# A change to a kernel

A Trainium2 kernel in raw Bass. Each change is traced through the code before it is run; then its result is given, and at the end why.

## The inputs

From the reference program:

~~~python
kernel_name = 'mk_conv_seq_d2_conv_nchw96_r2_b770cd'
~~~

The reference program's inputs, by name, type and shape:

~~~text
x: float32 [4, 48, 128, 128]
L0_conv_norm1_g: float32 [48]
L0_conv_norm1_b: float32 [48]
L0_conv_qkv_w: float32 [144, 48]
L0_conv_qkv_b: float32 [144]
L0_conv_rpb_table: float32 [225, 4]
L0_conv_proj_w: float32 [48, 48]
L0_conv_proj_b: float32 [48]
L0_conv_norm2_g: float32 [48]
L0_conv_norm2_b: float32 [48]
L0_conv_fc1_w: float32 [192, 48]
L0_conv_fc1_b: float32 [192]
L0_conv_fc2_w: float32 [48, 192]
L0_conv_fc2_b: float32 [48]
L0_conv_rel_idx: int32 [64, 64]
L1_conv_w1: float32 [288, 48]
L1_conv_g1: float32 [288]
L1_conv_b1: float32 [288]
L1_conv_m1: float32 [288]
L1_conv_v1: float32 [288]
L1_conv_wd: float32 [288, 1, 3, 3]
L1_conv_gd: float32 [288]
L1_conv_bd: float32 [288]
L1_conv_md: float32 [288]
L1_conv_vd: float32 [288]
L1_conv_w2: float32 [48, 288]
L1_conv_g2: float32 [48]
L1_conv_b2: float32 [48]
L1_conv_m2: float32 [48]
L1_conv_v2: float32 [48]
~~~

## The kernel

This version passes the check below. Parts that the changes do not touch are left out, as marked.

~~~python
from contextlib import ExitStack
import numpy as np
import concourse.bass as bass
from concourse import mybir
F32 = mybir.dt.float32
I32 = mybir.dt.int32
ALU = mybir.AluOpType
ACT = mybir.ActivationFunctionType
AX_X = mybir.AxisListType.X
P = 128
B, C, H, W = 4, 48, 128, 128
WS, NH = 8, 4
HD = C // NH
NT = WS * WS
EPS = 1e-5
ONE = 64
GW = 64
PAIRS = GW // (2 * WS)
TOK = PAIRS * 2 * NT
GROUPS = B * (H // WS) * (W // GW)
VB = 2 * 2 * HD
NB = 96
MID = 112
HID0 = 4 * C
HID1 = 288
PH, PW = 8, 8
PIN, POUT = (PH + 2) * (PW + 2), PH * PW
PC, PR = 8, 16
PATCHES = PC * PR
MROWS = 112
HALF = PC * PW
SC = HALF + 2
CH = 96
CHUNKS = HID1 // CH
TCH = 32
LOADS = CH // TCH
TAPROW = 32
HALVES = B * 2
STRIPS = GROUPS // 2
EXPANDS = PATCHES // 4
DEPTHS = CH // 4
# ... lines 42 to 49 left out
def prepare_tables(nc, d, block, scratch, psum, kb, kb_set):
    ctx = ExitStack()
    sb = lambda n, s, t=F32: ctx.enter_context(nc.sbuf_tensor(n, s, t))
    sem = lambda n: ctx.enter_context(nc.semaphore(n))
    ids = sb("ids", [P, NT * NT], I32)
    table, number = sb("table", [P, 2, NH]), sb("number", [P, 2])
# ... lines 56 to 58 left out
    eps = sb("eps_d", [P, 1])
# ... lines 60 to 68 left out
        sem(n) for n in ("hot", "looked_up", "b_copied", "b_stored", "kb_loaded"))
# ... lines 70 to 78 left out
    def _(pool):
# ... lines 80 to 84 left out
    def _(sp):
        for dst, src in ((ids[:, :], d["rel_idx"].partition_broadcast(P)), (number[:, :], d["number"])):
# ... lines 87 to 90 left out
        for t, rows in ((0, slice(0, P)), (1, slice(P, d["table"].shape[0]))):
# ... lines 92 to 99 left out
        for s in range(2):
            for h in range(NH):
                src = d["rel_bias"][h].rearrange("(n m) -> n m", m=NT)
# ... lines 103 to 115 left out
    def _(dve):
# ... lines 117 to 144 left out
    def _(act):
# ... lines 146 to 160 left out
    def _(pe):
        pe.wait_ge(table_loaded, 32)
        pe.wait_ge(hot, 2)
        for j in range(BLOCKS):
            for t in range(2):
                mm = nc.tensor.matmul(psum[0:NH, j, :], table[:, t, :], onehot[:, t, 512 * j:512 * j + 512],
# ... lines 167 to 171 left out
        for u in range(CHUNKS * NU):
# ... lines 173 to 175 left out
            for k in range(UNIT):
                mm = nc.tensor.matmul(psum[0:MROWS, u % 8, CH * k:CH * k + CH], places[:, j + k, 0:MROWS],
                                      taps[:, CH * c:CH * c + CH], start=True, stop=True)
            mm.then_inc(mat_ready, 1)
        pe.wait_ge(copied_a, NU // 2 * CHUNKS)
        pe.wait_ge(copied_v, NU // 2 * CHUNKS)
    return ctx, kb_loaded, mats_stored
def attention(nc, d):
    with ExitStack() as ctx:
        sb = lambda n, s, t=F32: ctx.enter_context(nc.sbuf_tensor(n, s, t))
        sem = lambda n: ctx.enter_context(nc.semaphore(n))
        ident = sb("ident", [P, P])
        headmask = sb("headmask", [P, NH])
        eps = sb("eps", [P, 1])
# ... lines 190 to 214 left out
        psum = ctx.enter_context(nc.psum_tensor("psum1", [P, 8, 512], F32))
# ... lines 216 to 222 left out
        w_loaded, fixed, w_bias, w_ready = sem("w_loaded"), sem("fixed"), sem("w_bias"), sem("w_ready")
        ident_put, lnrow_put = sem("ident_put"), sem("lnrow_put")
        x_loaded = [sem(f"x_loaded{s}") for s in range(2)]
        stored = [sem(f"mid_stored{s}") for s in range(2)]
        x_turned, x_copied, sum_done, cen_done, sq_done, var_done, ln_done, rstd_done, xn_done = (
            sem(n) for n in ("x_turned", "x_copied", "sum_done", "cen_done", "sq_done", "var_done", "ln_done",
                             "rstd_done", "xn_done"))
        xnT_ready, xnT_copied, qk_ready, q_copied, kb_done = (
            sem(n) for n in ("xnT_ready", "xnT_copied", "qk_ready", "q_copied", "kb_done"))
        v_ready, v_copied, s_ready, top_done, sub_done, exp_done = (
            sem(n) for n in ("v_ready", "v_copied", "s_ready", "top_done", "sub_done", "exp_done"))
        pT_ready, pT_copied, o_ready, den_done, rden_done, prob_done, oT_copied, y_ready, res_done = (
            sem(n) for n in ("pT_ready", "pT_copied", "o_ready", "den_done", "rden_done", "prob_done", "oT_copied",
                             "y_ready", "res_done"))
        sum2_done, cen2_done, sq2_done, var2_done, ln2_done, rstd2_done, mid_done = (
            sem(n) for n in ("sum2_done", "cen2_done", "sq2_done", "var2_done", "ln2_done", "rstd2_done", "mid_done"))
        HALF_G = PAIRS * NH // 2
        W_LOADS = 9
        W_FIXED, FIXED = 3, 18
        def has(g):
            return not isinstance(g, int) or 0 <= g < GROUPS
        def schedule(eng, step):
            for i in range(-4, 6):
                step(i, i % 2)
            with eng.Fori(6, GROUPS - 7, 2) as i:
                step(i, 0)
                step(i + 1, 1)
            for i in range(GROUPS - 6, GROUPS + 4):
                step(i, i % 2)
        block = ctx.enter_context(nc.Block(name="attention"))
        @block.gpsimd
        def _(pool):
            constants = [(t[...], 0.0) for t in (w_qk, w_v, w_o)]
# ... lines 256 to 263 left out
        def _(act):
            act.wait_ge(fixed, W_FIXED)
            for dst, src in ((ident[:, :], d["ident"]), (headmask[:, :], d["headmask"]), (qkv_w[:, :], d["qkv_wT"]),
# ... lines 267 to 269 left out
                act.dma_start(dst, src).then_inc(w_loaded, 16)
# ... lines 271 to 273 left out
        def _(dve):
# ... lines 275 to 277 left out
            for s in range(2):
                last = nc.vector.tensor_copy(qa[s][0:NT, :].rearrange("q (n t) -> q n t", n=2 * PAIRS),
                                             bc(ident[0:NT, 0:NT], 1, 2 * PAIRS))
            last.then_inc(ident_put, 1)
            nc.vector.tensor_scalar(w_qk[0:C, 0:C], qkv_w[:, 0:C], ln_g[:, 0:1], HD ** -0.5, ALU.mult, ALU.mult)\
                .then_inc(w_ready, 1)
            nc.vector.tensor_scalar(w_qk[0:C, ONE:ONE + C], qkv_w[:, C:2 * C], ln_g[:, 0:1], None, ALU.mult)\
                .then_inc(w_ready, 1)
            nc.vector.tensor_scalar(w_v[0:C, 0:C], qkv_w[:, 2 * C:3 * C], ln_g[:, 0:1], None, ALU.mult)\
                .then_inc(w_ready, 1)
            dve.wait_ge(w_bias, 1)
            nc.vector.tensor_tensor(lnrow[:, :], ps_x[0:1, 0:3 * C], qkv_b[:, :], ALU.add).then_inc(lnrow_put, 1)
            dve.wait_ge(lnrow_put, 1)
            one = slice(ONE, ONE + 1)
            nc.vector.tensor_scalar(w_qk[one, 0:C], lnrow[:, 0:C], HD ** -0.5, None, ALU.mult).then_inc(w_ready, 1)
            nc.vector.tensor_copy(w_qk[one, ONE:ONE + C], lnrow[:, C:2 * C]).then_inc(w_ready, 1)
            nc.vector.tensor_copy(w_v[one, 0:C], lnrow[:, 2 * C:3 * C]).then_inc(w_ready, 1)
        @block.tensor
        def _(pe):
# ... lines 297 to 301 left out
        def _(sp):
# ... lines 303 to 315 left out
        def _(pe):
            pe.wait_ge(w_ready, 6)
            pe.wait_ge(ident_put, 1)
            pe.wait_ge(fixed, FIXED)
            pe.wait_ge(kb_loaded, 16 * 2 * NH)
            def step(i, s):
                if isinstance(i, int):
                    for sem, g in ((v_copied, i), (x_copied, i + 3), (res_done, i - 3), (oT_copied, i - 2)):
                        if has(g):
                            pe.wait_ge(sem, g + 1)
                if has(i):
# ... lines 327 to 329 left out
                    for n in range(2 * PAIRS):
                        p, w = divmod(n, 2)
                        mm = nc.tensor.matmul(ps_s[NT * w:NT * w + NT, p // 2, 256 * (p % 2):256 * (p % 2) + 256],
                                              qa[s][:, NT * n:NT * n + NT], kb[s][:, n, :, :], start=True, stop=True)
                    mm.then_inc(s_ready, 1)
# ... lines 335 to 341 left out
                if has(i + 2):
                    for p in range(PAIRS):
                        mm = nc.tensor.transpose(ps_t[0:C, P * p:P * p + P], xn[s][:, p, :], ident[:, :])
                    mm.then_inc(xnT_ready, 1)
# ... lines 346 to 349 left out
                if has(i - 1):
                    wait(pe, pT_copied, 2 * i - 2)
                    for p in range(PAIRS):
                        if p % (PAIRS // 2) == 0:
                            pe.wait_ge(prob_done, 2 * i - 1 + p // (PAIRS // 2))
                        for h in range(2):
                            src = prob[1 - s][:, NH * p + 2 * h:NH * p + 2 * h + 2, :]
                            at = 256 * (p % 2) + P * h
                            mm = nc.tensor.transpose(ps_p[:, p // 2, at:at + P], src, ident[:, :])
                        if p % (PAIRS // 2) == 1:
                            mm.then_inc(pT_ready, 1)
                if has(i + 4):
                    for p in range(PAIRS):
                        mm = nc.tensor.transpose(ps_x[:, C * p:C * p + C], xs[s][:, P * p:P * p + P], ident[0:C, 0:C])
                    mm.then_inc(x_turned, 1)
                if has(i - 2):
                    pe.wait_ge(oT_copied, i - 1)
                    wait(pe, res_done, i - 2)
                    for p in range(PAIRS):
                        mm = nc.tensor.matmul(ps_y[:, C * p:C * p + NB], oT[:, P * p:P * p + P], w_o[:, :],
                                              start=True, stop=True)
                    mm.then_inc(y_ready, 1)
                if has(i - 1):
                    pe.wait_ge(pT_copied, 2 * i)
                    for p in range(PAIRS):
                        for w in range(2):
                            for h in range(2):
                                at = VB * (2 * p + h) + 2 * HD * w
                                tok = P * p + NT * w
                                mm = nc.tensor.matmul(ps_o[32 * h:32 * h + 2 * HD, tok:tok + NT], vb[1 - s][:, at:at + 2 * HD],
                                                      probT[:, p, h, NT * w:NT * w + NT], start=True, stop=True)
                    mm.then_inc(o_ready, 1)
                if has(i + 1):
                    if has(i + 4):
                        pe.wait_ge(x_copied, i + 5)
                    for p in range(PAIRS):
                        mm = nc.tensor.matmul(ps_x[:, C * p:C * p + NB], xnT[1 - s][:, P * p:P * p + P], w_v[:, :],
                                              start=True, stop=True)
                    mm.then_inc(v_ready, 1)
            schedule(pe, step)
        @block.vector
        def _(dve):
            def step(i, s):
                def total(k):
                    r = slice(HALF_G * k, HALF_G * (k + 1))
                    nc.vector.tensor_reduce(den[1 - s][:, r], prob[1 - s][:, r, :], AX_X, ALU.add).then_inc(den_done, 1)
# ... lines 396 to 412 left out
                if has(i - 3):
                    dve.wait_ge(res_done, i - 2)
                    nc.vector.tensor_reduce(sums2[1 - s][:, :], m, AX_X, ALU.add).then_inc(sum2_done, 1)
                if has(i - 1):
                    inverse(1)
                if has(i + 3):
                    dve.wait_ge(x_copied, i + 4)
                    x = xtok[:, bass.ds(i + 3, 1), :, :].rearrange("q g p c -> q (g p) c")
                    nc.vector.tensor_reduce(sums[1 - s][:, :], x, AX_X, ALU.add).then_inc(sum_done, 1)
                if has(i - 3):
                    dve.wait_ge(sum2_done, i - 2)
                    nc.vector.scalar_tensor_tensor(cen2[1 - s][:, :, :], bc(sums2[1 - s][:, :], 2, C), -1.0 / C, m,
                                                   ALU.mult, ALU.add).then_inc(cen2_done, 1)
# ... lines 426 to 429 left out
                if has(i + 3):
                    dve.wait_ge(sum_done, i + 4)
                    x = xtok[:, bass.ds(i + 3, 1), :, :].rearrange("q g p c -> q (g p) c")
                    nc.vector.scalar_tensor_tensor(cen[1 - s][:, :, :], bc(sums[1 - s][:, :], 2, C), -1.0 / C, x,
                                                   ALU.mult, ALU.add).then_inc(cen_done, 1)
# ... lines 435 to 438 left out
                if has(i + 1):
                    dve.wait_ge(qk_ready, i + 2)
                    nc.vector.tensor_copy(qa[1 - s][ONE:ONE + C, :], ps_k[0:C, :]).then_inc(q_copied, 1)
                if has(i + 3):
                    dve.wait_ge(sq_done, i + 4)
                    nc.vector.tensor_reduce(sq_sums[1 - s][:, :], sq[:, :, :], AX_X, ALU.add).then_inc(var_done, 1)
                if has(i - 3):
                    dve.wait_ge(sq2_done, i - 2)
                    nc.vector.tensor_reduce(sq_sums2[1 - s][:, :], sq2[:, :, :], AX_X, ALU.add).then_inc(var2_done, 1)
            schedule(dve, step)
        @block.scalar
        def _(act):
            nc.scalar.preload_act_table_set("natural_log_exp_and_others")
            def keys(i, s, heads):
                for h in heads:
                    last = nc.scalar.activation(
# ... lines 455 to 457 left out
            def step(i, s):
# ... lines 459 to 465 left out
                if has(i):
                    act.wait_ge(v_ready, i + 1)
                    for h in range(2):
                        for w in range(2):
                            dst = vb[s][NT * h:NT * h + NT, :].rearrange(
                                "q (b w h e) -> q b w h e", w=2, h=2, e=HD)[:, :, w, h, :]
                            src = ps_x[NT * w:NT * w + NT, 0:PAIRS * C].rearrange("q (b h e) -> q b h e", h=2, e=HD)
                            last = nc.scalar.activation(dst, src[:, :, h, :], ACT.Copy)
                    last.then_inc(v_copied, 1)
# ... lines 475 to 488 left out
                if has(i + 4):
                    if isinstance(i, int) and i == 5:
                        act.wait_ge(mats_stored[0], 16 * LOADS * 2)
                        act.wait_ge(mats_stored[1], 16 * LOADS)
# ... lines 493 to 508 left out
        def _(pool):
            def step(i, s):
                if has(i - 1):
                    for k in range(2):
                        r = slice(HALF_G * k, HALF_G * (k + 1))
                        pool.wait_ge(rden_done, 2 * i - 1 + k)
                        nc.gpsimd.tensor_tensor(prob[1 - s][:, r, :], prob[1 - s][:, r, :], bc(rden[1 - s][:, r], 2, NT),
                                                ALU.mult).then_inc(prob_done, 1)
                if has(i - 4):
                    pool.wait_ge(rstd2_done, i - 3)
                    nc.gpsimd.tensor_tensor(mid[s][:, :, 0:C], cen2[s][:, :, :], bc(rstd2[s][:, :], 2, C),
                                            ALU.mult).then_inc(mid_done, 1)
# ... lines 521 to 524 left out
                if has(i + 3):
                    pool.wait_ge(cen_done, i + 4)
                    nc.gpsimd.tensor_tensor(sq[:, :, :], cen[1 - s][:, :, :], cen[1 - s][:, :, :], ALU.mult).then_inc(sq_done, 1)
# ... lines 528 to 531 left out
def mlp(nc, d, block, room, psum, stored, emptied):
    REST = HID0 - P
    with ExitStack() as ctx:
        used = [0]
        def sb(name, shape):
            size = int(np.prod(shape[1:]))
            at, used[0] = used[0], used[0] + size
            t = room[0:shape[0], at:at + size]
            if len(shape) == 2:
                return t
            axes = "abc"[:len(shape) - 1]
            return t.rearrange(f"q ({' '.join(axes)}) -> q {' '.join(axes)}", **dict(zip(axes, shape[1:])))
        sem = lambda n: ctx.enter_context(nc.semaphore(n))
        ident = sb("ident2", [P, P])
        fc1, bias_row = sb("fc1", [C, HID0]), sb("bias_row", [1, HID0])
        g, b = sb("g2", [C, 1]), sb("b2", [C, 1])
        w1 = sb("w1", [P, HID0])
        w2 = sb("w2", [P, NT])
# ... lines 550 to 557 left out
        assert used[0] <= PATCHES * CH
        ps_t, ps_h, ps_y = psum[:, 0:2, :], psum[:, 2:5, :], psum[:, 5:7, :]
        fixed, w_loaded, w_bias, w_ready = sem("m_fixed"), sem("m_loaded"), sem("m_bias"), sem("m_ready")
        loaded = [sem(f"mid_loaded{s}") for s in range(2)]
        gelu_done, y_done = emptied
        turned, ln_copied, x_copied, hid_ready, y_ready = (
            sem(n) for n in ("m_turned", "m_ln_copied", "m_x_copied", "m_hid_ready", "m_y_ready"))
        def has(j):
            return not isinstance(j, int) or 0 <= j < STRIPS
        def schedule(eng, step):
            for j in range(-1, 4):
                step(j, j % 2)
            with eng.Fori(4, STRIPS - 5, 2) as j:
                step(j, 0)
                step(j + 1, 1)
            for j in range(STRIPS - 4, STRIPS + 1):
                step(j, j % 2)
        @block.sync
        def _(sp):
# ... lines 577 to 580 left out
            for dst, src in ((ident[:, :], d["ident"]), (fc1[:, :], d["fc1_wT"]), (g[:, :], d["n2_g"]), (b[:, :], d["n2_b"]),
                             (w2[:, 0:C], d["fc2_wT"][0:P, :]), (w2r[0][0:REST, 0:C], d["fc2_wT"][P:HID0, :]),
                             (w2r[1][REST:P, 0:C], d["fc2_wT"][P:HID0, :]), (b1[:, :], d["fc1_b"][0:P, :]),
                             (b1r[0:REST, :], d["fc1_b"][P:HID0, :]), (b1r[REST:P, :], d["fc1_b"][P:HID0, :]),
                             (b2c[0:C, :], d["fc2_b"]), (b2c[ONE:ONE + C, :], d["fc2_b"])):
                sp.dma_start(dst, src).then_inc(w_loaded, 16)
# ... lines 587 to 599 left out
            schedule(sp, step)
        @block.tensor
        def _(pe):
            pe.wait_ge(w_loaded, 16 * 12)
            nc.tensor.matmul(ps_y[0:1, 0, 0:HID0], b[:, :], fc1[:, :], start=True, stop=True).then_inc(w_bias, 1)
            pe.wait_ge(w_ready, 3)
            def step(j, s):
                if has(j + 1):
# ... lines 608 to 610 left out
                    for k in range(2):
                        for p in range(PAIRS):
                            mm = nc.tensor.transpose(ps_t[0:MID, k, P * p:P * p + P], mid[1 - s][:, k, p, :], ident[:, :])
                    mm.then_inc(turned, 1)
                if has(j - 1):
                    pe.wait_ge(gelu_done, 3 * j)
                    wait(pe, y_done, j - 2)
                    for half in range(2):
                        for k in range(2):
                            mm = nc.tensor.matmul(ps_y[64 * k:64 * k + 64, 1 - s, :], w2r[k][:, :] if half else w2[:, :],
                                                  hid[1 - s][:, 2 if half else k, :], start=(half == 0), stop=(half == 1))
                    mm.then_inc(y_ready, 1)
                if has(j):
                    pe.wait_ge(ln_copied, j + 1)
                    for k in range(2):
                        wait(pe, gelu_done, 3 * j - 2 + k)
                        nc.tensor.matmul(ps_h[:, k, :], w1[:, 0:P], lnT[s][:, k, :], start=True, stop=True)\
                            .then_inc(hid_ready, 1)
                    wait(pe, gelu_done, 3 * j)
                    for k in range(2):
                        mm = nc.tensor.matmul(ps_h[REST * k:REST * k + REST, 2, :], w1[:, P:HID0], lnT[s][:, k, :],
                                              start=True, stop=True)
                    mm.then_inc(hid_ready, 1)
            schedule(pe, step)
        @block.vector
        def _(dve):
            for t in (w1, w2, w2r[0], w2r[1]):
                nc.vector.memset(t[...], 0.0)
            nc.vector.memset(b2c[:, :], 0.0).then_inc(fixed, 1)
            for t in (lnT[0], lnT[1], xT[0], xT[1], y[0], y[1]):
                last = nc.vector.memset(t[...], 0.0)
            last.then_inc(w_ready, 1)
            dve.wait_ge(w_ready, 1)
            for s in range(2):
                nc.vector.memset(lnT[s][ONE:ONE + 1, :, :], 1.0)
            dve.wait_ge(w_loaded, 16 * 12)
            dve.wait_ge(w_bias, 1)
            nc.vector.tensor_copy(bias_row[:, :], ps_y[0:1, 0, 0:HID0]).then_inc(w_ready, 1)
            nc.vector.tensor_scalar(w1[0:C, :], fc1[:, :], g[:, 0:1], None, ALU.mult)
            dve.wait_ge(w_ready, 2)
            nc.vector.tensor_copy(w1[ONE:ONE + 1, :], bias_row[:, :]).then_inc(w_ready, 1)
            def step(j, s):
                if has(j - 1):
# ... lines 654 to 657 left out
                    nc.vector.tensor_tensor(y[1 - s][:, :, 1:GW + 1].rearrange("q r (n c) -> q n r c", c=WS),
                                            px(ps_y[:, 1 - s, :]), px(xT[1 - s][:, :]), ALU.add).then_inc(y_done, 1)
                if has(j + 1):
                    wait(dve, y_done, j)
                    dve.wait_ge(turned, j + 2)
                    for k in range(2):
                        r = slice(64 * k, 64 * k + C)
                        last = nc.vector.tensor_scalar(xT[1 - s][r, :], ps_t[ONE:ONE + C, k, :], b2c[r, 0:1], None, ALU.add)
                    last.then_inc(x_copied, 1)
            schedule(dve, step)
        @block.scalar
        def _(act):
            act.wait_ge(w_ready, 3)
            def step(j, s):
                if has(j + 1):
                    act.wait_ge(turned, j + 2)
                    nc.scalar.activation(lnT[1 - s][0:C, :, :].rearrange("q k t -> q (k t)"),
                                         ps_t[0:C, :, :].rearrange("q k t -> q (k t)"), ACT.Copy).then_inc(ln_copied, 1)
                if has(j):
                    for k in range(3):
                        act.wait_ge(hid_ready, 3 * j + k + 1)
                        nc.scalar.activation(hid[s][:, k, :], ps_h[:, k, :], ACT.Gelu,
                                             bias=(b1r if k == 2 else b1)[:, 0:1]).then_inc(gelu_done, 1)
            schedule(act, step)
def conv(nc, d):
    with ExitStack() as ctx:
        sb = lambda n, s: ctx.enter_context(nc.sbuf_tensor(n, s, F32))
        sem = lambda n: ctx.enter_context(nc.semaphore(n))
        ident = sb("ident3", [P, P])
        eps = sb("eps3", [P, 1])
        w1 = sb("ew", [P, CHUNKS, CH])
        w2 = sb("pw", [P, CHUNKS, NT])
        q = {n: sb(f"q_{n}", [CH, C]) for n in "gvt"}
        c2 = {n: sb(f"c_{n}", [P, 1]) for n in "gbmvt"}
        SLOTS = 5
        SIDE = HALF // 2 + 2
# ... lines 694 to 703 stand in the diff
        h2T = [sb(f"h2T{s}", [P, 2, PART * POUT]) for s in range(2)]
        y = sb("yc", [P, PR * PH, PC // 2 * PW])
        psum = ctx.enter_context(nc.psum_tensor("psum2", [P, 8, 512], F32))
        ring = [psum[:, s, :] for s in range(4)]
        ps_t = [psum[:, 4 + k, :] for k in range(2)]
# ... lines 709 to 714 stand in the diff
        y_ready, y_done, y_stored = sem("c_y_ready"), sem("c_y_done"), sem("c_y_stored")
        img_stored = [sem(f"img_stored{s}") for s in range(2)]
        mlp_gelu, mlp_done = sem("gelu_done"), sem("m_y_done")
        STEPS = [(pc, a, PART) for pc in range(PC // 2) for a in range(0, PR, PART)]
        NSTEP = len(STEPS)
        def schedule(eng, first, chunk):
            first()
            with eng.Fori(0, HALVES // 2 - 1, 1) as b:
                for hx in range(2):
                    for c in range(CHUNKS):
                        chunk(b, hx, c, False)
# ... lines 726 to 735 stand in the diff
            return slot_of[:j].count(slot_of[j])
        def place_of(j):
            s = slot_of[j]
            before = [i for i in range(j) if slot_of[i] == s]
            return s, before[-1] + 1 if before else max(i for i in range(PR) if slot_of[i] == s) + 1 - PR
        def number(b, hx, c):
            return 2 * CHUNKS * b + CHUNKS * hx + c
        def before_expand(k):
            return (EXPANDS + DEPTHS) // 2 * k
        def before_depthwise(k):
            return (EXPANDS + DEPTHS) // 2 * k + EXPANDS // 2
        def evacuate(activation, j, expand):
            bank = ring[j % 4]
            if expand:
                p0 = PATCHES // 2 * (j % 2) + 4 * (j // 2)
                dst = h1[0:PIN, :, p0:p0 + 4].rearrange("q c p -> q p c")
                src = bank[0:PIN, 0:4 * CH].rearrange("q (p c) -> q p c", c=CH)
            else:
                dst = h2[:, :, 4 * j:4 * j + 4].rearrange("q p c -> q c p")
                src = bank[POUT * (j % 2):POUT * (j % 2) + POUT, 0:4 * PATCHES].rearrange("q (c p) -> q c p", c=4)
            if activation:
# ... lines 757 to 791 stand in the diff
                nc.gpsimd.memset(t, value).then_inc(fixed, 1)
                pool.wait_ge(fixed, n + 1)
            loads = [(ident[:, :], d["ident"]), (w1[0:C, :, :], d["w1T"]), (w1[ONE:ONE + C, :, :], d["w1T"])]
            loads += [(e[n], d[f"bn1_{n}"].partition_broadcast(P)) for n in "gbmv"]
            loads += [(w2[0:CH, k, 0:C], d["w2T"][CH * k:CH * k + CH, :]) for k in range(CHUNKS)]
            loads += [(q[n][:, :], d[f"bn2_{n}"].partition_broadcast(CH)) for n in "gv"]
            loads += [(c2[n][r:r + C, :], d[f"bn2_{n}"].rearrange("(c a) -> c a", a=1)) for n in "gbmv" for r in (0, ONE)]
            assert len(loads) == 20
            for dst, src in loads:
# ... lines 801 to 806 stand in the diff
                slot, nth = place_of(j)
                wait(pool, cut, nth)
                lo, hi, off = piece_rows(j)
                for r in range(2):
# ... lines 811 to 818 stand in the diff
            sp.wait_ge(fixed, FIXED)
            for s in range(LOADS):
                sp.dma_start(mats[s][0:MROWS, :, :], d["conv_mats"][s]).then_inc(mats_loaded[s], 16)
            for s in range(2):
                sp.wait_ge(img_stored[s], 32 * (STRIPS // 2))
            def load_half(b, hx, h):
                for j in range(PR):
                    slot, nth = place_of(j)
                    wait(sp, cut, PR * h + nth)
                    lo, hi, off = piece_rows(j)
                    for r in range(2):
                        x0 = HALF * hx + HALF // 2 * r
                        sp.dma_start(piece[slot][ONE * r:ONE * r + C, off:off + hi - lo, :],
                                     d["img_images"][:, b, lo:hi, x0:x0 + SIDE]).then_inc(piece_loaded[slot], 16)
            def chunk(b, hx, c, last):
                k = number(b, hx, c)
                if not last:
                    for s in range(LOADS):
# ... lines 837 to 843 stand in the diff
                    for r in range(2):
                        sp.dma_start(d["out"][4 * b + 2 * hx + r], y[64 * r:64 * r + C, 0:H, :].rearrange("c y x -> c (y x)"))\
                            .then_inc(y_stored, 16)
            schedule(sp, lambda: None, chunk)
            sp.wait_ge(y_stored, 32 * HALVES + 32)
        @block.tensor
        def _(pe):
            pe.wait_ge(w_ready, 5)
            def bank_free(before, j):
                wait(pe, unit_dve if j % 2 else unit_act, before + (j - 4) // 2 + 1)
# ... lines 854 to 870 stand in the diff
                        pe.wait_ge(mats_loaded[j // (DEPTHS // LOADS)], 16 * (k + 1))
                    for u in range(2):
                        bank_free(before_depthwise(k), j + u)
                    for n in range(4):
                        for u in range(2):
                            ch = 4 * (j + u) + n
                            mm = nc.tensor.matmul(ring[(j + u) % 4][POUT * u:POUT * u + POUT, PATCHES * n:PATCHES * (n + 1)],
                                                  mats[ch // TCH][:, ch % TCH, :], h1[:, ch, :], start=True, stop=True)
                            if n == 3:
                                mm.then_inc(unit_ready, 1)
            def first():
# ... lines 882 to 899 stand in the diff
                            for p in range(m):
                                patch = PR * (pc + PC // 2 * r) + a + p
                                at = POUT * (m * r + p)
                                mm = nc.tensor.transpose(ps_t[n % 2][0:CH, at:at + POUT], h2[:, patch, :],
                                                         ident[0:POUT, 0:POUT])
                        mm.then_inc(turned, 1)
                    if n >= 1:
                        m = STEPS[n - 1][2]
                        pe.wait_ge(copied, NSTEP * k + n)
                        if n >= 3:
                            pe.wait_ge(y_done, NSTEP * k + n - 2)
                        for r in range(2):
                            mm = nc.tensor.matmul(ps_y[(n - 1) % 2][64 * r:64 * r + 64, 0:POUT * m], w2[:, c, :],
                                                  h2T[(n - 1) % 2][:, r, :], start=True, stop=True)
                        mm.then_inc(y_ready, 1)
            schedule(pe, first, chunk)
        @block.scalar
        def _(act):
            act.wait_ge(w_loaded, 16 * 20)
# ... lines 919 to 940 stand in the diff
        @block.vector
        def _(dve):
            dve.wait_ge(root, 3)
            for t, v in ((e, 1), (q, 1), (c2, 1)):
                last = nc.vector.reciprocal(t["v"][...], t["t"][...])
            last.then_inc(w_ready, 1)
            dve.wait_ge(w_ready, 1)
            for t in (e, q, c2):
                last = nc.vector.tensor_tensor(t["t"][...], t["v"][...], t["g"][...], ALU.mult)
            last.then_inc(w_ready, 1)
            dve.wait_ge(w_ready, 2)
            for t in (e, c2):
                nc.vector.tensor_tensor(t["m"][...], t["m"][...], t["t"][...], ALU.mult)
            nc.vector.tensor_tensor(w1[:, :, :], w1[:, :, :], e["t"], ALU.mult)
            nc.vector.tensor_tensor(w2[0:CH, :, 0:C], w2[0:CH, :, 0:C], bc(q["t"][:, :], 1, CHUNKS), ALU.mult)\
                .then_inc(w_ready, 1)
            dve.wait_ge(w_ready, 3)
            for t in (e, c2):
                last = nc.vector.tensor_tensor(t["b"][...], t["b"][...], t["m"][...], ALU.subtract)
            last.then_inc(w_ready, 1)
            dve.wait_ge(w_ready, 4)
# ... lines 962 to 978 stand in the diff
                rows = slice(PH * a, PH * (a + m))
                cols = slice(PW * pc, PW * pc + PW)
                dst = y[:, rows, cols]
                src = ps_y[n % 2][:, 0:POUT * m].rearrange("q (r x) -> q r x", x=PW)
                if c == 0:
                    if n == 0:
                        dve.wait_ge(y_stored, 32 * (2 * b + hx) + 32)
# ... lines 986 to 992 stand in the diff
                    last.then_inc(y_done, 1)
                elif c == CHUNKS - 1:
                    nc.vector.scalar_tensor_tensor(dst, src, c2["b"][:, 0:1], dst, ALU.add, ALU.add).then_inc(y_done, 1)
                else:
# ... lines 997 to 1018 stand in the diff
    d["tok_mid"] = d["tok_mid"].rearrange("g q (p e) -> g q p e", e=MID)
    d["img_strips"] = d["img_mid"].rearrange("c (j r) x -> c j r x", r=WS)
    d["img_images"] = d["img_mid"].rearrange("c (b y) x -> c b y x", b=B)
    attention(nc, d)
    conv(nc, d)
def tap_places():
    places = np.zeros((TAPROW + 1, POUT, P), np.float32)
    for r in range(PH):
        for c in range(PW):
            for t in range(9):
                places[t, r * PW + c, (r + t // 3) * (PW + 2) + c + t % 3] = 1
    places[TAPROW, :, PIN] = 1
    return places
def head_mask():
    mask = np.zeros((P, NH), np.float32)
    for h in range(NH):
        mask[ONE + HD * h:ONE + HD * (h + 1), h] = 1
    return mask
def kernel(**inputs):
    from concourse.bacc import Bacc
    from concourse.bass_utils import run_bass_kernel_spmd
    L0 = lambda n: np.asarray(inputs["L0_conv_" + n])
    L1 = lambda n: np.asarray(inputs["L1_conv_" + n])
    x = np.asarray(inputs["x"])
    groups = x.reshape(B, C, H // WS, WS, W // GW, GW // WS, WS).transpose(0, 2, 4, 1, 5, 3, 6)
    arrays = {
        "x_groups": groups.reshape(GROUPS, C, TOK),
        "n1_g": L0("norm1_g").reshape(C, 1), "n1_b": L0("norm1_b").reshape(C, 1),
        "qkv_wT": L0("qkv_w").T, "qkv_b": L0("qkv_b").reshape(1, 3 * C),
        "table": L0("rpb_table"), "rel_idx": L0("rel_idx").reshape(NT * NT),
        "proj_wT": L0("proj_w").T, "proj_b": L0("proj_b").reshape(1, C),
        "n2_g": L0("norm2_g").reshape(C, 1), "n2_b": L0("norm2_b").reshape(C, 1),
        "fc1_wT": L0("fc1_w").T, "fc1_b": L0("fc1_b").reshape(HID0, 1),
        "fc2_wT": L0("fc2_w").T, "fc2_b": L0("fc2_b").reshape(C, 1),
        "w1T": L1("w1").T, "wd": L1("wd").reshape(HID1, 9).T, "w2T": L1("w2").T,
        "ident": np.eye(P, dtype=np.float32), "headmask": head_mask(), "places": tap_places(),
        "number": np.arange(2 * P, dtype=np.float32).reshape(2, P).T,
    }
    for k, bn in (("1", "bn1"), ("2", "bn2")):
        for n in "gbmv":
            arrays[f"{bn}_{n}"] = L1(n + k)
# ... lines 1060 to 1064 left out
    halves = (B, W // HALF, 2, C, H, HALF // 2)
    for n, shape in (("conv_mats", (HID1 // TCH, MROWS, TCH, POUT)), ("rel_bias", (NH, NT * NT)),
                     ("tok_mid", (GROUPS, P, PAIRS * MID)), ("img_mid", (C, B * H, W + 2))):
        d[n] = nc.dram_tensor(n, shape, F32, kind="Internal").ap()
    d["out"] = nc.dram_tensor("out", (B * 4, C, H * HALF // 2), F32, kind="ExternalOutput").ap()
    block_program(nc, d)
    got = run_bass_kernel_spmd(nc, [arrays], core_ids=[0]).results[0]["out"]
    return got.reshape(halves).transpose(0, 3, 4, 1, 2, 5).reshape(B, C, H, W)
~~~

## The check

Each version is built for the chip and then run in the instruction-level simulator with its race detector on. The run must end, and the outputs must be finite and agree with the reference within bounds. A version can fail by a data race, a semaphore race, a deadlock, NaN or inf, wrong values, a read of memory that it has not written, or a refusal by the build. The simulator fills memory that was never written with NaN and refuses most reads of bytes that still belong to an earlier tile.

## Change 1, to the kernel above

~~~diff
--- before.py
+++ after.py
@@ -694,10 +694,9 @@
         BIAS = (C, ONE + C)
         PART = 4
         piece = [sb(f"piece{s}", [P, PH + 2, SIDE]) for s in range(SLOTS)]
-        xp = sb("xp", [P, PATCHES // 2, PIN])
+        xp = [sb(f"xp{s}", [P, PATCHES // 2, PIN]) for s in range(2)]
         h1 = sb("h1", [P, CH, PATCHES])
-        et = sb("expand_bn", [P, 5, CHUNKS, CH])
-        e = {n: et[:, j] for j, n in enumerate("gbmvt")}
+        e = {n: h1[:, CHUNKS * j:CHUNKS * (j + 1), 0:CH] for j, n in enumerate("gbmvt")}
         room = sb("room", [P, PATCHES * CH])
         h2 = room[0:POUT, :].rearrange("q (p c) -> q p c", c=CH)
         mats = [sb(f"mats{s}", [P, TCH, POUT]) for s in range(LOADS)]
@@ -709,6 +708,7 @@
         ps_y = [psum[:, 6 + s, :] for s in range(2)]
         fixed, w_loaded, root, w_ready = sem("c_fixed"), sem("c_loaded"), sem("c_root"), sem("c_ready")
         piece_loaded, first_loaded, cut, border_set = [sem(f"piece_loaded{s}") for s in range(SLOTS)], sem("first_loaded"), sem("cut"), sem("border_set")
+        ones_row = sem("ones_row")
         mats_loaded = [sem(f"mats_loaded{s}") for s in range(LOADS)]
         unit_ready, unit_act, unit_dve = sem("unit_ready"), sem("unit_act"), sem("unit_dve")
         turned, copied = sem("c_turned"), sem("c_copied")
@@ -726,10 +726,14 @@
             for hx in range(2):
                 for c in range(CHUNKS):
                     chunk(HALVES // 2 - 1, hx, c, hx == 1 and c == CHUNKS - 1)
-        CUT = CHUNKS - 2
+        LEAD = 2
+        assert EXPANDS == 2 * NSTEP
+        def units_at(n):
+            at = 2 * (n + LEAD - 1)
+            return range(0, 2 * LEAD, 2) if n == 0 else range(at, min(at + 2, EXPANDS), 2)
         def more(b, hx):
             return not (hx == 1 and isinstance(b, int))
-        FIXED = 2 + 5 + 2 + SLOTS + 1 + LOADS + 2 + 2 * SLOTS
+        FIXED = 2 + 5 + 2 + SLOTS + 2 + LOADS + 1 + 2 * SLOTS
         slot_of = [0] + [1 + j % (SLOTS - 2) for j in range(1, PR - 1)] + [SLOTS - 1]
         PER_HALF = [slot_of.count(s) for s in range(SLOTS)]
         def nth_in_slot(j):
@@ -757,35 +761,35 @@
                 return nc.scalar.activation(dst, src, ACT.Relu)
             return nc.vector.tensor_scalar(dst, src, 0.0, None, ALU.max)
         block = ctx.enter_context(nc.Block(name="mlp_conv"))
-        def cut_piece(copy, j):
+        def cut_piece(hx, j):
             slot, _ = place_of(j)
             src = piece[slot][:, :, :]
             src = bass.AP(src.tensor, src.offset, [list(src.ap[0]), [PW, PC // 2], [SIDE, PH + 2], [1, PW + 2]])
-            dst = xp[:, :, :].rearrange("k (c j) (r x) -> k j c r x", j=PR, x=PW + 2)[:, j]
-            copy(dst, src).then_inc(cut, 1)
-        def close_borders(eng, memset, hx, h):
+            dst = xp[hx][:, :, :].rearrange("k (c j) (r x) -> k j c r x", j=PR, x=PW + 2)[:, j]
+            nc.gpsimd.tensor_copy(dst, src).then_inc(cut, 1)
+        def close_borders(pool, hx, h):
             def ones(r):
                 at = ONE * r + 32
-                return xp[at:at + 32, :, :].rearrange("k (c j) (r x) -> k c j r x", j=PR, x=PW + 2)
-            eng.wait_ge(cut, PR * (h + 1))
+                return xp[hx][at:at + 32, :, :].rearrange("k (c j) (r x) -> k c j r x", j=PR, x=PW + 2)
+            pool.wait_ge(cut, PR * (h + 1))
             if hx == 0:
-                last = memset(ones(0)[:, 0, :, :, 0], 0.0)
+                last = nc.gpsimd.memset(ones(0)[:, 0, :, :, 0], 0.0)
             else:
-                last = memset(ones(1)[:, PC // 2 - 1, :, :, PW + 1], 0.0)
+                last = nc.gpsimd.memset(ones(1)[:, PC // 2 - 1, :, :, PW + 1], 0.0)
             last.then_inc(border_set, 1)
-            eng.wait_ge(border_set, 2 * h + 1)
+            pool.wait_ge(border_set, 2 * h + 1)
             for r in range(2):
-                memset(ones(r)[:, :, 0, 0, :], 0.0)
-                last = memset(ones(r)[:, :, PR - 1, H - PH * (PR - 1) + 1:, :], 0.0)
+                nc.gpsimd.memset(ones(r)[:, :, 0, 0, :], 0.0)
+                last = nc.gpsimd.memset(ones(r)[:, :, PR - 1, H - PH * (PR - 1) + 1:, :], 0.0)
             last.then_inc(border_set, 1)
         def piece_rows(j):
             lo, hi = max(PH * j - 1, 0), min(PH * j + PH + 1, H)
             return lo, hi, lo - (PH * j - 1)
         @block.gpsimd
         def _(pool):
-            constants = [(t[...], 0.0) for t in (w1, w2, *c2.values(), *h2T, *piece, xp)]
+            constants = [(t[...], 0.0) for t in (w1, w2, *c2.values(), *h2T, *piece, *xp)]
             constants += [(t[96:P, :, :], 0.0) for t in mats]
-            constants += [(h1[96:P, :, :], 1.0), (eps[:, :], EPS)]
+            constants += [(eps[:, :], EPS)]
             constants += [(t[at:at + 32, :, :], 1.0) for t in piece for at in (32, ONE + 32)]
             assert len(constants) == FIXED
             for n, (t, value) in enumerate(constants):
@@ -801,6 +805,9 @@
                 pool.dma_start(dst, src).then_inc(w_loaded, 16)
             nc.gpsimd.memset(y[:, :, :], 0.0).then_inc(y_stored, 32)
             pool.wait_ge(y_stored, 32)
+            pool.wait_ge(w_ready, 5)
+            nc.gpsimd.memset(h1[96:P, :, :], 1.0).then_inc(ones_row, 1)
+            pool.wait_ge(ones_row, 1)
             for s in range(2):
                 pool.wait_ge(img_stored[s], 32 * (H // WS // 2))
             for j in range(PR):
@@ -811,8 +818,19 @@
                     pool.dma_start(piece[slot][ONE * r:ONE * r + C, off:off + hi - lo, :],
                                    d["img_images"][:, 0, lo:hi, HALF // 2 * r:HALF // 2 * r + SIDE]).then_inc(first_loaded, 16)
                 pool.wait_ge(first_loaded, 32 * (j + 1))
-                cut_piece(nc.gpsimd.tensor_copy, j)
-            close_borders(pool, nc.gpsimd.memset, 0, 0)
+                cut_piece(0, j)
+            close_borders(pool, 0, 0)
+            for h in range(1, HALVES):
+                pool.wait_ge(unit_ready, 2 * before_depthwise(CHUNKS * (h - 1)))
+                for j in range(PR):
+                    slot, _ = place_of(j)
+                    pool.wait_ge(piece_loaded[slot], 32 * (PER_HALF[slot] * (h - 1) + nth_in_slot(j) + 1))
+                    if j:
+                        pool.wait_ge(cut, PR * h + j)
+                    else:
+                        pool.wait_ge(border_set, 2 * h)
+                    cut_piece(h % 2, j)
+                close_borders(pool, h % 2, h)
         mlp(nc, d, block, room, psum, img_stored, (mlp_gelu, mlp_done))
         @block.sync
         def _(sp):
@@ -837,7 +855,7 @@
                         sp.wait_ge(unit_ready, 2 * before_depthwise(k) + DEPTHS // LOADS * (s + 1))
                         sp.dma_start(mats[s][0:MROWS, :, :], d["conv_mats"][LOADS * ((c + 1) % CHUNKS) + s])\
                             .then_inc(mats_loaded[s], 16)
-                if c == CUT and more(b, hx):
+                if c == 0 and more(b, hx):
                     load_half(b + hx, 1 - hx, 2 * b + hx + 1)
                 if c == CHUNKS - 1:
                     sp.wait_ge(y_done, NSTEP * (k + 1))
@@ -854,17 +872,16 @@
             def emptied(before):
                 pe.wait_ge(unit_act, before)
                 pe.wait_ge(unit_dve, before)
-            def expand(k, c):
-                for j in range(0, EXPANDS, 2):
+            def expand(k, c, hx, j):
+                for u in range(2):
+                    bank_free(before_expand(k), j + u)
+                for p in range(4):
                     for u in range(2):
-                        bank_free(before_expand(k), j + u)
-                    for p in range(4):
-                        for u in range(2):
-                            rows = slice(ONE * u, ONE * u + ONE)
-                            mm = nc.tensor.matmul(ring[(j + u) % 4][0:PIN, CH * p:CH * p + CH], xp[rows, 2 * j + p, :],
-                                                  w1[rows, c, :], start=True, stop=True)
-                            if p == 3:
-                                mm.then_inc(unit_ready, 1)
+                        rows = slice(ONE * u, ONE * u + ONE)
+                        mm = nc.tensor.matmul(ring[(j + u) % 4][0:PIN, CH * p:CH * p + CH], xp[hx][rows, 2 * j + p, :],
+                                              w1[rows, c, :], start=True, stop=True)
+                        if p == 3:
+                            mm.then_inc(unit_ready, 1)
             def depthwise(k):
                 for j in range(0, DEPTHS, 2):
                     if j % (DEPTHS // LOADS) == 0:
@@ -882,18 +899,21 @@
                 pe.wait_ge(mlp_gelu, 3 * STRIPS)
                 pe.wait_ge(mlp_done, STRIPS)
                 pe.wait_ge(border_set, 2)
-                expand(0, 0)
+                pe.wait_ge(ones_row, 1)
+                for j in range(0, EXPANDS, 2):
+                    expand(0, 0, 0, j)
             def chunk(b, hx, c, last):
                 k = number(b, hx, c)
                 emptied(before_depthwise(k))
                 depthwise(k)
-                if not last:
-                    if c == CHUNKS - 1:
-                        pe.wait_ge(border_set, 2 * (2 * b + hx + 2))
-                    expand(k + 1, (c + 1) % CHUNKS)
-                if last:
-                    emptied(before_expand(k + 1))
+                if not last and c == CHUNKS - 1:
+                    pe.wait_ge(border_set, 2 * (2 * b + hx + 2))
                 for n in range(NSTEP + 1):
+                    if not last:
+                        for j in units_at(n):
+                            expand(k + 1, (c + 1) % CHUNKS, (hx + 1) % 2 if c == CHUNKS - 1 else hx, j)
+                    if last and n == 0:
+                        emptied(before_expand(k + 1))
                     if n < NSTEP:
                         pc, a, m = STEPS[n]
                         for r in range(2):
@@ -919,22 +939,21 @@
             nc.scalar.activation(e["t"], e["v"], ACT.Sqrt, bias=eps[:, :]).then_inc(root, 1)
             nc.scalar.activation(q["t"][:, :], q["v"][:, :], ACT.Sqrt, bias=eps[0:CH, :]).then_inc(root, 1)
             nc.scalar.activation(c2["t"][:, :], c2["v"][:, :], ACT.Sqrt, bias=eps[:, :]).then_inc(root, 1)
-            def units(before, expand):
-                for j in range(0, EXPANDS if expand else DEPTHS, 2):
+            def units(before, expand, which):
+                for j in which:
                     act.wait_ge(unit_ready, 2 * before + j + 1)
                     evacuate(True, j, expand).then_inc(unit_act, 1)
             def chunk(b, hx, c, last):
                 k = number(b, hx, c)
-                units(before_depthwise(k), False)
-                if not last:
-                    units(before_expand(k + 1), True)
+                units(before_depthwise(k), False, range(0, DEPTHS, 2))
                 for n in range(NSTEP):
-                    m = STEPS[n][2]
+                    if not last:
+                        units(before_expand(k + 1), True, units_at(n))
                     act.wait_ge(turned, NSTEP * k + n + 1)
                     nc.scalar.activation(h2T[n % 2][0:CH, :, :].rearrange("q r t -> q (r t)"), ps_t[n % 2][0:CH, :],
                                          ACT.Copy).then_inc(copied, 1)
             def first():
-                units(0, True)
+                units(0, True, range(0, EXPANDS, 2))
                 for s in range(2):
                     act.wait_ge(img_stored[s], 32 * (STRIPS // 2))
             schedule(act, first, chunk)
@@ -962,17 +981,12 @@
             for at, row in zip((32, ONE + 32), BIAS):
                 lanes = slice(at, at + 32)
                 last = nc.vector.scalar_tensor_tensor(
-                    w1[lanes, :, :].rearrange("q k c -> q (k c)"), e["b"][lanes, :, :].rearrange("q k c -> q (k c)"),
-                    ident[lanes, row:row + 1], w1[lanes, :, :].rearrange("q k c -> q (k c)"), ALU.mult, ALU.add)
+                    w1[lanes, :, :], e["b"][lanes, :, :], ident[lanes, row:row + 1], w1[lanes, :, :], ALU.mult, ALU.add)
             last.then_inc(w_ready, 1)
-            def next_piece(j, h):
-                slot, _ = place_of(j)
-                dve.wait_ge(piece_loaded[slot], 32 * (PER_HALF[slot] * (h - 1) + nth_in_slot(j) + 1))
-                cut_piece(nc.vector.tensor_copy, j)
-            def units(before, expand):
-                for j in range(1, EXPANDS if expand else DEPTHS, 2):
-                    dve.wait_ge(unit_ready, 2 * before + j + 1)
-                    evacuate(False, j, expand).then_inc(unit_dve, 1)
+            def units(before, expand, which):
+                for j in which:
+                    dve.wait_ge(unit_ready, 2 * before + j + 2)
+                    evacuate(False, j + 1, expand).then_inc(unit_dve, 1)
             def add(n, b, hx, c, k):
                 pc, a, m = STEPS[n]
                 dve.wait_ge(y_ready, NSTEP * k + n + 1)
@@ -986,7 +1000,7 @@
                     for r in range(2):
                         t = slice(64 * r, 64 * r + C)
                         p0 = PR * pc + a
-                        x = xp[t, p0:p0 + m, :].rearrange("k j (r x) -> k j r x", x=PW + 2)[:, :, 1:PH + 1, 1:PW + 1]
+                        x = xp[hx][t, p0:p0 + m, :].rearrange("k j (r x) -> k j r x", x=PW + 2)[:, :, 1:PH + 1, 1:PW + 1]
                         last = nc.vector.tensor_tensor(
                             y[t, rows, cols].rearrange("q (j r) x -> q j r x", j=m),
                             ps_y[n % 2][t, 0:POUT * m].rearrange("q (j r x) -> q j r x", j=m, x=PW), x, ALU.add)
@@ -997,22 +1011,16 @@
                     nc.vector.tensor_tensor(dst, src, dst, ALU.add).then_inc(y_done, 1)
             def chunk(b, hx, c, last):
                 k = number(b, hx, c)
-                units(before_depthwise(k), False)
-                if not last:
-                    units(before_expand(k + 1), True)
-                cutting = c == CUT and more(b, hx)
+                units(before_depthwise(k), False, range(0, DEPTHS, 2))
                 for n in range(NSTEP + 1):
+                    if not last:
+                        units(before_expand(k + 1), True, units_at(n))
                     if n >= 1:
                         add(n - 1, b, hx, c, k)
-                    if cutting and n < PR:
-                        next_piece(n, 2 * b + hx + 1)
-                if cutting:
-                    close_borders(dve, nc.vector.memset, 1 - hx, 2 * b + hx + 1)
             def first():
-                units(0, True)
+                units(0, True, range(0, EXPANDS, 2))
                 for s in range(2):
                     dve.wait_ge(img_stored[s], 32 * (STRIPS // 2))
-            assert NSTEP >= PR
             schedule(dve, first, chunk)
 def block_program(nc, d):
     d["mid_strips"] = d["tok_mid"].rearrange("(j k) q e -> j q k e", k=2)
~~~

### Trace

**Step 1. The hunks.**
- 694: `xp` becomes two tensors. `et` goes, and `e[n]` becomes the view `h1[:, 3j:3j+3, 0:96]`.
- 709: new semaphore `ones_row`.
- 726: `CUT` goes, `LEAD = 2` and `units_at(n)` come, and the `FIXED` sum is rewritten.
- 757: `cut_piece` and `close_borders` take `xp[hx]` and always run on gpsimd. The constants list changes.
- 801, 811: after `w_ready` 5 the pool sets `h1[96:P]` to 1.0. It then cuts halves 1 to 7.
- 837: SP calls `load_half` at `c == 0`.
- 854, 882: PE `expand` handles one pair of units, inside the `n` loop.
- 919, 962, 997: ACT and DVE evacuate by `units_at(n)`. The residual reads `xp[hx]`. DVE loses its cutting. The bias instruction uses 3-D operands.

**Step 2. Space.** Bytes per partition: ident 512, eps 4, w1 1152, w2 768, q 3·192 = 576, c2 20, pieces 5·10·34·4 = 6800, xp 2·25600 = 51200, h1 49152, room 49152, mats 3·8192 = 24576, h2T 4096, y 16384. The total is 204392. The Trainium skill's SBUF page gives about 208 KiB usable, so roughly 8,400 remain.

**Step 3. `FIXED`.** Formula: 2+5+2+5+2+3+1+10 = 30. List: w1, w2, five c2, two h2T, five pieces, two xp (17), three mats (20), eps (21), ten ones lanes (31)? The first group is 2+5+2+5+2 = 16, not 17, so the list ends at 30. The assert holds.

**Step 4. `e` inside `h1`.** Views cover channels 0 to 14 and columns 0 to 95, and do not overlap. The loads write g, b, m and v, and ACT's `Sqrt` follows `w_loaded` 320 and writes `t`. Does anything overwrite them early? The old constant `h1[96:P]` is gone from the list, and the new memset follows `pool.wait_ge(w_ready, 5)`. The fifth increment sits on DVE's last reader of `e["b"]`, and DVE is a strict FIFO. Evacuations write `h1[0:100]` only after `unit_ready`, and PE first passes `w_ready` 5 and `ones_row` 1. So partitions 96 to 99 receive ones first and data later, while 100 to 127 keep ones on every column. The depthwise matmul over 128 rows reads no stale `e` value and no NaN, because evacuation fills rows 0 to 99 for all channels and patches.

**Step 5. Operand shapes.** `scalar_tensor_tensor` now takes `[32, 3, 96]` for output, in0 and in1, with lanes starting at 32 or 96 on every SBUF input. That is the same quadrant, and dim 0 alone steps partitions. The DMA into `e[n]` has a destination of row step 128 and unit last dim. The source shape depends partly on left-out lines 1060 to 1064. A printed load already puts `w1T`, made as 48 by 288, into `w1[0:C, :, :]`, but that destination is contiguous. The gapped one remains a small unknown.

**Step 6. Could waiting for `w_ready` hang the pool?** DVE's conv prologue is traced after its mlp part, as is ACT's. The printed mlp parts wait on mlp semaphores and on no pool increment from conv. The chain is mlp, `root`, `w_ready`, `ones_row`, first cuts, `border_set` 2, then PE. It has no cycle.

**Step 7. `units_at`.** `NSTEP` = 4·4 = 16 and `EXPANDS` = 32. n=0 gives 0, 2; n=1 gives 4; n=7 gives 16; n=14 gives 30; n=15 and 16 give nothing. That is 16 pairs. ACT's loop to 15 and DVE's to 16 both cover them.

**Step 8. `h2` before the transposes.** PE formerly ran all expands first. Is `h2` complete now at n=0? For j=2, `bank_free` waits `unit_act` for before+(-2)//2+1 = before. For j=3 it waits `unit_dve` for before+(-1)//2+1 = before. With before = 28(k+1), every depthwise unit of chunk k has been evacuated. The last chunk calls `emptied(before_expand(k + 1))` at n=0. `LEAD = 2` is exactly sufficient.

**Step 9. Banks and progress.** At n=1, j=4 needs pair 0 evacuated, done at step 0. At n=8, j=18 needs pair 14, evacuated at step 6 on both engines. At n=14, j=30 needs pair 26, from step 12. PE's `copied` at n needs ACT step n-1, and `y_done` n-2 needs DVE's `add(n - 3)` in step n-2. Each depends only on PE steps already issued, so there is no cycle. `ps_t[n%2]` is protected by the previous iteration's `copied`. `ps_y` at n=1 and 2 has no `y_done` wait, yet the `unit_dve` ≥ 28(k+1) wait follows chunk k-1's adds in DVE order. Even units keep to even banks, so the two row halves never share one.

**Step 10. `h1` overwrite.** Expand evacuations of k+1 wait on a `unit_ready` issued after `depthwise(k)`. Matmuls finish in program order by the skill's TensorE page, so the reads are over.

**Step 11. Reuse of `xp`.** For half h the pool waits `unit_ready` ≥ 56·3(h-1)+32: 32 at h=1, 200 at h=2, 1040 at h=7. At h=2 it overwrites `xp[0]`, last used by PE for chunk 2's expand, which ended below count 200. DVE's residual reads came in chunk 0, before evacuations without which PE cannot reach 200. Half 1's expands and residual use `xp[1]`. PE enters half h after `border_set` ≥ 2(h+1), which is the final border memset, and its index `(hx + 1) % 2` selects that buffer at `c == 2`.

**Step 12. Cuts and loads.** `wait(sp, cut, PR*h + nth)`: h=1, j=0 gives 1; j=4 (slot 2) gives 18, after j=1. The pool waits `piece_loaded` in full multiples of 32, and with SP's wait on `cut` each slot has one piece in flight. SP's block in `load_half` resolves, since the pool needs only expands already issued for that chunk. Calls cover h=1 to 7, matching `range(1, HALVES)`. Removed DVE waits on `piece_loaded` and `cut` reappear on the pool, and gpsimd touches SBUF only. Border memsets wait for all cuts, and the overlapping column memset is waited on by `2 * h + 1`.

**Step 13. Weighing.** No fault appears in the printed lines. The riskiest new access is PE's transpose of `h2` at n=0, closed by `bank_free` at j=2 and 3. The `xp` overwrite is closed by the pool's `unit_ready` wait. What remains is how the builder takes the gapped DMA into `e`. The forecast is that the version should pass.

Verdict before the run: it passes the check (chance of passing: 84 in 100).

### Result

The version passed the check. It also gave the right result on a Trainium2 chip.

## Why change 1 passed

A near version failed with a data race:

~~~text
RaceCondition: Single-core race (core 0)
WRITE(h1) without proper synchronization with prior op WRITE(h1) which is Pool instruction #900, but this WRITE is only synchronized with Pool instructions through #899.
Prior Instruction I-2930 :  PL Memset wait:S[c_ready]>=5 out=[dt.float32@h1_set+1179648:[[12288, 32], [1, 12288]]] mode=Const constant=1065353216  update:S[ones_row]++1
Current Instruction I-10788 : ACT Activation wait:S[unit_ready]>=1 out=[dt.float32@h1_set:[[12288, 100], [1, 4], [128, 96]]] in=[dt.float32@psum2_set:[[4096, 100], [1, 384]], 0, 1, 0] func=ActivationFunctionType.Relu  update:S[unit_act]++1
~~~

From that version to this one (the hunks that bear on the fault; one other is left out):

~~~diff
--- before.py
+++ after.py
@@ -806,4 +806,7 @@
             nc.gpsimd.memset(y[:, :, :], 0.0).then_inc(y_stored, 32)
             pool.wait_ge(y_stored, 32)
+            pool.wait_ge(w_ready, 5)
+            nc.gpsimd.memset(h1[96:P, :, :], 1.0).then_inc(ones_row, 1)
+            pool.wait_ge(ones_row, 1)
             for s in range(2):
                 pool.wait_ge(img_stored[s], 32 * (H // WS // 2))
@@ -818,16 +821,15 @@
                 cut_piece(0, j)
             close_borders(pool, 0, 0)
-            pool.wait_ge(w_ready, 5)
-            nc.gpsimd.memset(h1[96:P, :, :], 1.0).then_inc(ones_row, 1)
-            def chunk(b, hx, c, last):
-                if c == 0 and more(b, hx):
-                    h = 2 * b + hx + 1
-                    pool.wait_ge(unit_ready, 2 * before_depthwise(number(b, hx, c)))
-                    for j in range(PR):
-                        slot, _ = place_of(j)
-                        pool.wait_ge(piece_loaded[slot], 32 * (PER_HALF[slot] * (h - 1) + nth_in_slot(j) + 1))
-                        cut_piece(1 - hx, j)
-                    close_borders(pool, 1 - hx, h)
-            schedule(pool, lambda: None, chunk)
+            for h in range(1, HALVES):
+                pool.wait_ge(unit_ready, 2 * before_depthwise(CHUNKS * (h - 1)))
+                for j in range(PR):
+                    slot, _ = place_of(j)
+                    pool.wait_ge(piece_loaded[slot], 32 * (PER_HALF[slot] * (h - 1) + nth_in_slot(j) + 1))
+                    if j:
+                        pool.wait_ge(cut, PR * h + j)
+                    else:
+                        pool.wait_ge(border_set, 2 * h)
+                    cut_piece(h % 2, j)
+                close_borders(pool, h % 2, h)
         mlp(nc, d, block, room, psum, img_stored, (mlp_gelu, mlp_done))
         @block.sync
@@ -898,7 +900,7 @@
                 pe.wait_ge(mlp_done, STRIPS)
                 pe.wait_ge(border_set, 2)
+                pe.wait_ge(ones_row, 1)
                 for j in range(0, EXPANDS, 2):
                     expand(0, 0, 0, j)
-                pe.wait_ge(ones_row, 1)
             def chunk(b, hx, c, last):
                 k = number(b, hx, c)
~~~

The easiest place to break is the first fill of `h1`. The change drops the early constant `(h1[96:P, :, :], 1.0)` because `e` now lives in `h1`, so the memset must come after the batch-norm readers and before the first evacuation. Its range, partitions 96 to 127, meets the 100 partitions that an expand evacuation writes on 96 to 99.

Here `pool.wait_ge(w_ready, 5)` holds the memset behind the last use of `e`. `pe.wait_ge(ones_row, 1)` stands before the first `expand(0, 0, 0, j)`. An evacuation waits on `unit_ready`, which only PE matmuls issued behind that wait raise, so it inherits the order.

The near version issued the memset after `close_borders(pool, 0, 0)`, whose increments already release PE, and PE waited on `ones_row` only after the expands. The message names the pair: Pool memset I-2930, which updates `ones_row`, and ACT Relu I-10788, which waits only for `unit_ready` 1 and is ordered only through Pool #899, while the memset is #900. A late memset could put 1.0 over data in rows 96 to 99; that value damage was not run.

The rule, that two writes to the same bytes need an order, is the message's; the chain that supplies it is in the code.

The trace in hindsight. Step 4 decided it: it found both the wait for `w_ready` 5 and PE's wait for `ones_row` before any evacuation, which is the order the near version lacked. Step 13 instead named the `h2` transposes as the riskiest access; that chain also recounts correctly, with `before` = 28(k+1) for j = 2 and 3. Step 3's tallies "(17)", "(20)", "(21)" and "31?" are false: they are 16, 19, 20 and 30, and the same step corrects the first and last. The 204392 bytes and the pool thresholds 32, 200 and 1040 recount. Step 5 leaned partly on left-out lines for the gapped load into `e`; the pass settles that the build takes it. Step 12 left out the new waits `PR * h + j` and `2 * h` between cuts.

To carry over. When a constant fill is moved later because its buffer now holds temporaries first, check both sides: it must wait for the last reader of the temporaries, and the first overlapping writer must be ordered after it, here through a PE wait placed before the matmuls that release the evacuations.
